# A change to a kernel

A Trainium2 kernel in Tile. Each change is traced through the code before it is run; then its result is given, and at the end why.

## The inputs

From the reference program:

~~~python
kernel_name = 'mk_macaron_d1_jaxref_r2_6da5e8'
~~~

The reference program's inputs, by name, type and shape:

~~~text
L0_attn_x: float32 [8, 1024, 512]
L0_attn_Wq: float32 [512, 512]
L0_attn_bq: float32 [512]
L0_attn_Wk: float32 [512, 512]
L0_attn_bk: float32 [512]
L0_attn_Wv: float32 [512, 512]
L0_attn_bv: float32 [512]
L0_attn_Wo: float32 [512, 512]
L0_attn_bo: float32 [512]
L0_ffn_w_router: float32 [512, 32]
L0_ffn_w_gate: float32 [32, 512, 512]
L0_ffn_w_up: float32 [32, 512, 512]
L0_ffn_w_down: float32 [32, 512, 512]
~~~

## The kernel

This version passes the check below. Parts that the changes do not touch are left out, as marked.

~~~python
import math
from contextlib import ExitStack
from types import SimpleNamespace
import numpy as np
import concourse.bass as bass
import concourse.tile as tile
from concourse import mybir
from concourse._compat import with_exitstack
from concourse.bass_types import dram_disjoint_views
from concourse.masks import make_identity, make_upper_triangular
F32 = mybir.dt.float32
I32 = mybir.dt.int32
BF16 = mybir.dt.bfloat16
AF = mybir.ActivationFunctionType
ALU = mybir.AluOpType
AX = mybir.AxisListType
PSUM = bass.MemoryType.PSUM
DRAM = bass.MemoryType.DRAM
P = 128
NHEAD = 16
HD = 32
EPS = 1e-5
CAPACITY_FACTOR = 1.25
G = 8
WAIT, PE, DVE = "wait", "pe", "dve"
def at_once(steps):
    while True:
        try:
            next(steps)
        except StopIteration as end:
            return end.value
def sorted_steps(widths):
    cuts = [r for r in range(len(widths)) if r == 0 or widths[r] != widths[r - 1]]
    return [(a, z, widths[a]) for a, z in zip(cuts, [*cuts[1:], len(widths)])]
class Block:
# ... lines 36 to 41 left out
        self.last = self.C - (self.NB - 1) * P
# ... lines 43 to 57 left out
    def constants(self, pool, w_router):
        nc = self.nc
        self.ident = pool.tile([P, P], F32, name="ident")
        make_identity(nc, self.ident)
        self.before = pool.tile([P, P], F32, name="before")
        make_upper_triangular(nc, self.before, val=1.0, diag=False)
        self.ones = pool.tile([P, P], F32, name="ones")
        nc.vector.memset(self.ones, 1.0)
        self.rev = pool.tile([P, G, self.E], F32, name="rev")
# ... lines 67 to 70 left out
        self.token = pool.tile([P, self.NT], F32, name="token")
# ... lines 72 to 75 left out
        self.w_router = pool.tile([P, self.KD, self.E], F32, name="w_router")
        nc.sync.dma_start(self.w_router, w_router.rearrange("(k p) e -> p k e", p=P))
        self.fold = pool.tile([P, self.E], F32, name="fold")
# ... lines 79 to 84 left out
        for n in (G // 2, G):
            self.going[n] = t = pool.tile([P, self.E, n + 1], F32, name=f"going{n}")
            nc.gpsimd.memset(t, 1.0)
            nc.gpsimd.memset(t[:, :, 0:1], 0.0)
        self.power = pool.tile([P, G], F32, name="power")
        nc.vector.memset(self.power, -0.5)
        NS, E, NB = self.NS, self.E, self.NB
        self.past, self.away, self.beyond = (
            pool.tile([P, self.NT], F32, name=name) for name in ("past", "away", "beyond")
        )
        for t, add in (
            (self.past, NS), (self.away, NS - E * P), (self.beyond, -self.T)
        ):
            nc.vector.tensor_scalar(t, self.token, float(add), None, ALU.add)
        R = NB * E
        self.own = pool.tile([R, E], F32, name="own")
        self.columns = pool.tile([R, R], F32, name="columns")
        self.number = pool.tile([E, 1], F32, name="number")
# ... lines 103 to 113 left out
        self.most = pool.tile([1, len(self.profiles) - 1, E], F32, name="most")
# ... lines 115 to 120 left out
        self.acts = [pool.tile([P, self.KF, self.C], F32, name=f"a{i}") for i in range(2)]
        for t in self.acts:
            nc.gpsimd.memset(t, 0.0)
    def stats(self, pool, mv, x):
        st = pool.tile([P, 6], F32, tag="bnst", bufs=4, name="st")
        self.nc.vector.bn_stats(st, x)
        self.nc.vector.bn_aggr(mv, st)
    def normalizing(self, pool, mv, to=None):
        nc, G = self.nc, mv.shape[1]
        r, n, r2, n2 = to or (
            pool.tile([P, G], F32, tag=name, name=name) for name in ("rstd", "nmr", "r2", "n2")
        )
        nc.vector.tensor_scalar(r, mv[:, :, 1], EPS, None, ALU.add)
        nc.gpsimd.tensor_tensor(r, r, self.power[:, 0:G], ALU.pow)
        yield WAIT, 2
        nc.vector.scalar_tensor_tensor(n, mv[:, :, 0], -1.0, r, ALU.mult, ALU.mult)
        nc.vector.tensor_scalar(r2, r, 0.5, 1.0, ALU.mult, ALU.add)
        nc.vector.tensor_scalar(n2, n, 0.5, None, ALU.mult)
        return r, n, r2, n2
    def normalize(self, h, x, by, j):
        r, n, _, _ = by
        self.nc.scalar.activation(
            h, x, AF.Identity, bias=n[:, j : j + 1], scale=r[:, j : j + 1]
        )
    def normalize_(self, h, x, by, j):
        r, n, _, _ = by
        self.nc.vector.tensor_scalar(
            h, x, r[:, j : j + 1], n[:, j : j + 1], ALU.mult, ALU.add
        )
    def rest(self, out, x, by, j, at=slice(0, P)):
        _, _, r2, n2 = by
        self.nc.vector.tensor_scalar(
            out, x, r2[at, j : j + 1], n2[at, j : j + 1], ALU.mult, ALU.add
        )
    def turned(self, psum, tag, x):
        tp = psum.tile([P, self.KD, P], F32, tag=tag, name="tp")
        for k in range(self.KD):
            self.nc.tensor.transpose(tp[:, k, :], x[:, k * P : (k + 1) * P], self.ident)
        return tp
    def transposed(self, psum, tag, out, x):
        self.copy(out, self.turned(psum, tag, x))
    def logits(self, hs, lg, pool, psum, tag, bufs=2, tags=None):
        xT = pool.tile([P, self.KD, 4 * P], F32, tag="xT", bufs=bufs, name="xT")
# ... lines 164 to 176 left out
        yield from self.routers(xT, lg, pool, psum, tag, bufs=1)
    def routers(self, xT, lg, pool, psum, tag, bufs, apart=False):
# ... lines 179 to 181 left out
        pl = psum.tile([P, 4 * P], F32, tag=tag, name="pl")
# ... lines 183 to 189 left out
        parts = pool.tile(
# ... lines 191 to 195 left out
        lp = psum.tile([P, 4, E], F32, tag=tag, name="lp")
# ... lines 197 to 206 left out
    ):
        nc, E, C, G = self.nc, self.E, self.C, lg.shape[1]
        rev = self.rev[:, 0:G, :]
        def wide(name):
            return pool.tile([P, G, E], F32, tag=name, bufs=2 if apart else 1, name=name)
        deep = 4 if apart else 2
        def narrow(name, dtype=F32, bufs=2):
            return pool.tile([P, G], dtype, tag=name, bufs=bufs, name=name)
        def over_e(x):
            return x.unsqueeze(2).to_broadcast([P, G, E])
        token = self.token[:, t0 : t0 + G]
        ex = wide("ex")
        taken = pool.tile(
# ... lines 220 to 223 left out
        row = pool.tile([P, G, 2], F32, tag="row", bufs=deep, name="row")
        yield DVE, 1.5
        nc.vector.tensor_reduce(mx, lg, AX.X, ALU.max)
        nc.vector.tensor_tensor(ex, lg, over_e(mx), ALU.subtract)
        nc.scalar.activation(ex, ex, AF.Exp)
        nc.vector.tensor_tensor(lg, lg, over_e(mx), ALU.is_equal)
        nc.vector.tensor_tensor(lg, lg, rev, ALU.mult)
        if apart:
            yield WAIT, 1
        yield DVE, 1.6
        nc.vector.tensor_reduce(m, lg, AX.X, ALU.max)
        nc.vector.tensor_tensor(oh, rev, over_e(m), ALU.is_equal)
        run = pool.tile([P, E, G + 1], F32, tag=f"run{G}", bufs=2, name="run")
        nc.vector.tensor_copy(taken[:, :, 0], carry)
        nc.vector.tensor_tensor_scan(
            run.rearrange("p e g -> p (e g)"),
            self.going[G].rearrange("p e g -> p (e g)"),
            taken.rearrange("p e g -> p (e g)"), 0.0, ALU.mult, ALU.add,
        )
        order = counted and counted(run[:, :, G])
        yield WAIT, 1
        yield PE, 1.2
        pp = psum.tile([P, E, G], F32, tag=tag, name="pp")
# ... lines 247 to 250 left out
        if apart:
            yield WAIT, 1
        nc.vector.tensor_tensor(lg, pp.rearrange("p e g -> p g e"), oh, ALU.mult)
        yield DVE, 1.2
        nc.vector.tensor_reduce(se, ex, AX.X, ALU.add)
        nc.vector.reciprocal(se, se)
        nc.vector.tensor_scalar(row[:, :, 1], se, 0.5, None, ALU.mult)
        nc.vector.tensor_copy(row[:, :, 0], token)
        pos, s, u = narrow("pos"), narrow("s"), narrow("u")
        slot = narrow("slot", I32, deep)
        nc.vector.tensor_reduce(pos, lg, AX.X, ALU.add)
        yield DVE, 1.5
        if order:
            at_once(order)
        tokens = slice(t0, t0 + G)
        nc.vector.tensor_scalar(u, pos, float(P), None, ALU.is_ge)
        for i in range(2, self.NB):
            nc.vector.scalar_tensor_tensor(u, pos, float(i * P), u, ALU.is_ge, ALU.add)
        nc.vector.scalar_tensor_tensor(s, m, float(-P), pos, ALU.mult, ALU.add)
        nc.vector.scalar_tensor_tensor(s, u, float((E - 1) * P), s, ALU.mult, ALU.add)
        nc.vector.tensor_tensor(s, s, self.away[:, tokens], ALU.subtract)
        nc.vector.scalar_tensor_tensor(s, pos, float(C), s, ALU.is_lt, ALU.mult)
        nc.vector.tensor_tensor(slot, s, self.past[:, tokens], ALU.add)
        if spare is not None:
# ... lines 275 to 288 left out
    def front(self, pool, psum, x, rest, spare, carry, table, ranked):
# ... lines 290 to 293 left out
        mv = pool.tile([P, NT, 2], F32, name="mv", bufs=1)
        r, n = (pool.tile([P, NT], F32, name=name, bufs=1) for name in ("rstd", "nmr"))
        xs, lgs, xTs, work = {}, {}, {}, []
        state = SimpleNamespace(carry=carry, next=0)
        def load(t):
            xs[t // 4] = xq = pool.tile([P, 4, D], F32, tag="xq", bufs=7, name="xq")
            n = 4 if t else 1
            for j in range(0, 4, n):
                nc.sync.dma_start(
                    xq[:, j : j + n, :],
                    x[(t + j) * P : (t + j + n) * P, :].rearrange("(j p) d -> p j d", p=P),
                )
        def tile_of(t):
            return xs[t // 4][:, t % 4, :]
        def scaled(g):
            at = slice(starts[g], starts[g] + sizes[g])
            return self.normalizing(
                pool, mv[:, at, :], (r[:, at], n[:, at], rest[0][:, at], rest[1][:, at])
            )
        def routed(g):
            def counted(counts):
                state.carry = counts
                state.next += 1
                if state.next == len(sizes):
                    return ranked(counts)
            while state.next < g:
                yield WAIT, 1
            yield from self.route(
                starts[g], lgs[g], pool, psum, "lp", state.carry, table, spare, True, counted
            )
        def products(t):
            g = group[t]
            lg, at = lgs[g], t // 4 * 4 - starts[g]
            yield from self.routers(
                xTs.pop(t // 4), lg[:, at : at + 4, :], pool, psum, "lp", bufs=2, apart=True
            )
            if t + 1 == starts[g] + sizes[g]:
                work.append(routed(g))
        def advance():
            for steps in list(work):
                try:
                    while (next(steps) or (WAIT,))[0] != WAIT:
                        pass
                except StopIteration:
                    work.remove(steps)
# ... lines 339 to 341 left out
        for i in range(-ahead, NT + 2):
            if 0 <= (t := i + soon) < NT:
                hs[t] = pool.tile([P, D], F32, tag="h", bufs=soon + 2, name="h")
# ... lines 345 to 351 left out
            if 0 <= i < NT:
                g = group[i]
                if i == starts[g]:
                    lgs[g] = pool.tile([P, sizes[g], E], F32, tag="lg", bufs=3, name="lg")
                if i % 4 == 0:
                    xTs[i // 4] = pool.tile([P, KD, 4 * P], F32, tag="xT", bufs=3, name="xT")
# ... lines 358 to 371 left out
    def sorted(self, pool, psum, tag, counts):
        nc, E, R = self.nc, self.E, self.NB * self.E
        keys, mine = pool.tile([R, E], F32, name="keys"), pool.tile([R, E], F32, name="mine")
        key, rank = pool.tile([R, 1], F32, name="key"), pool.tile([R, 1], F32, name="rank")
        matrix = pool.tile([R, R], F32, name="matrix")
        order, arm = pool.tile([1, E], I32, name="order"), pool.tile([1, 1], I32, name="arm")
        pc = psum.tile([P, E], F32, tag=tag, name="pc")
        nc.tensor.matmul(pc, self.ones, counts, start=True, stop=True)
        nc.vector.scalar_tensor_tensor(
            keys, pc[:R, :], float(E), self.rev[:R, 0, :], ALU.mult, ALU.add
        )
        nc.vector.tensor_tensor(mine, keys, self.own, ALU.mult)
        nc.vector.tensor_reduce(key, mine, AX.X, ALU.add)
        nc.vector.tensor_scalar(mine, keys, key, None, ALU.is_gt)
        nc.vector.tensor_reduce(rank, mine, AX.X, ALU.add)
        nc.vector.tensor_scalar(matrix, self.columns, rank, None, ALU.is_equal)
        def rest():
            pq = psum.tile([1, 2, E], F32, tag=tag, name="pq")
            for i, of in enumerate((self.number, key)):
                nc.tensor.matmul(
                    pq[:, i, :], of[0:E, :], matrix[0:E, 0:E], start=True, stop=True
                )
            yield
            n = len(self.profiles) - 1
            over = pool.tile([1, n, E], F32, name="over")
            some = pool.tile([1, n], F32, name="some")
            both = pool.tile([1, 1], F32, name="both")
            nc.vector.tensor_copy(order, pq[:, 0, :])
            for j in range(n):
                nc.vector.tensor_tensor(over[:, j, :], pq[:, 1, :], self.most[:, j, :], ALU.is_gt)
            nc.vector.tensor_reduce(some, over, AX.X, ALU.max)
            nc.vector.tensor_reduce(both, some, AX.X, ALU.add)
            nc.vector.tensor_copy(arm, both)
        return (matrix, order, arm), rest()
    def load(self, pool, order, r, weights, hold=None):
# ... lines 407 to 412 left out
        for name, w in zip(("wg", "wu", "wd"), weights):
            t = pool.tile([P, w.shape[1] // P, w.shape[2]], F32, tag=name, name=name)
# ... lines 415 to 419 left out
    def experts(self, table, ranks, src, dst, weights, loaded=None, others=None):
        nc, tc, E = self.nc, self.tc, self.E
        views = dram_disjoint_views(dst, E * self.NB + (self.NT if others else 0))
        F = mybir.EngineType
# ... lines 424 to 428 left out
        for i in tc.Switch(which, len(self.profiles)):
            widths = self.profiles[i]
            with (
                tc.tile_pool(name="ew", bufs=2) as wp,
                tc.tile_pool(name="ea", bufs=2) as ap,
                tc.tile_pool(name="eps", bufs=2, space=PSUM) as ps,
# ... lines 435 to 456 left out
class Expert:
    def __init__(self, s, pools, src, views, others=None):
        self.s, self.nc, self.others = s, s.nc, others
        self.wp, self.ap, self.ps = pools
        self.src, self.views = src, views
    def places(self, table, matrix):
        nc, s, ap, n = self.nc, self.s, self.ap, self.s.last
        E, R = s.E, s.NB * s.E
        self.come, self.go = (
            ap.tile([P, R], I32, tag=name, bufs=1, name=name) for name in ("come", "go")
        )
        ids, self.gates = (
            ap.tile([P, R], F32, tag=name, bufs=1, name=name) for name in ("ids", "gates")
        )
        self.matrix = matrix
        self.rows = rows = ap.tile([R, P, 2], F32, tag="slots", bufs=1, name="slots")
        nc.sync.dma_start(rows, table[0 : s.NS, :].rearrange("(r s) c -> r s c", s=P))
        nc.vector.tensor_copy(rows[R - E : R, n:P, :], rows[R - E : R, 0:n, :])
        for i, at in enumerate((ids, self.gates)):
            pt = self.ps.tile([P, R], F32, tag="tp", name="pt")
# ... lines 477 to 487 left out
    def parts(self, width):
        s = self.s
        return 1 if width <= (s.NB - 1) * P else 4 if width <= s.quarter else 2
    def quarters(self, widths):
# ... lines 492 to 497 left out
        last = slice(R - E, R)
        at = slice(R - E + few[0], R - E + few[-1] + 1)
        rows = ap.tile([R, 4, n * 2], F32, tag="four", bufs=1, name="four")
# ... lines 501 to 507 left out
        for i in range(2):
            pt = self.ps.tile([P, len(few)], F32, tag="tp", name="pt")
# ... lines 510 to 521 left out
    def begin(self, to):
        nc, s, ap = self.nc, self.s, self.ap
        to.mv = ap.tile([P, to.NB, 2], F32, tag="mv", name="mv")
        to.by = [
            ap.tile([P, to.NB], F32, tag=name, name=name) for name in ("rstd", "nmr", "r2", "n2")
        ]
        to.b = ap.tile([P, s.NB, s.D], F32, tag="b", name="b")
        to.bT = ap.tile([P, s.KD, s.C], F32, tag="bT", name="bT")
# ... lines 530 to 539 left out
        tps = [
            self.ps.tile([P, s.NB * P], F32, tag=tag, name="tp") for tag in ("tp", "up", "tp", "up")
        ]
        C = min(to.NB * P, s.C)
# ... lines 544 to 552 left out
    def gather(self, r, width):
        nc, s = self.nc, self.s
        NB = -(-width // P)
        x = self.ap.tile([P, s.NB, s.D], F32, tag="x", bufs=3, name="x")
        for i in range(NB):
            nc.gpsimd.indirect_dma_start(
                out=x[:, i, :], out_offset=None, in_=self.src,
                in_offset=bass.IndirectOffsetOnAxis(
                    ap=self.come[:, i * s.E + r : i * s.E + r + 1], axis=0
                ),
            )
        return SimpleNamespace(r=r, width=width, NB=NB, x=x)
    def fetch_others(self, r):
        s = self.s
        n = s.NT // s.E
        x = self.ap.tile([P, n, s.D], F32, tag="all", name="all")
        self.nc.sync.dma_start(
            x, self.src[r * n * P : (r + 1) * n * P, :].rearrange("(j p) d -> p j d", p=P)
        )
        return x
# ... lines 573 to 586 left out
    def measure(self, to):
        to.mv = self.ap.tile([P, to.NB, 2], F32, tag="mv", name="mv")
        for i in range(to.NB):
            self.s.stats(self.ap, to.mv[:, i, :], to.x[:, i, :])
        to.steps = self.s.normalizing(self.ap, to.mv)
        next(to.steps)
    def scales(self, to):
        to.by = at_once(to.steps)
    def normalize(self, to):
        to.b = self.ap.tile([P, self.s.NB, self.s.D], F32, tag="b", name="b")
        for i in range(to.NB):
            self.s.normalize(to.b[:, i, :], to.x[:, i, :], to.by, i)
    def rests(self, to):
# ... lines 600 to 602 left out
        if parts > 1:
            n, d = P // parts, s.D // parts
            to.rest = self.ap.tile([P, s.D // 2], F32, tag="rest", name="rest")
# ... lines 606 to 611 left out
    def transpose(self, to, ks):
        nc, s = self.nc, self.s
        C = min(to.NB * P, s.C)
        if 0 in ks:
            to.bT = self.ap.tile([P, s.KD, s.C], F32, tag="bT", name="bT")
        for k in ks:
            tp = self.ps.tile([P, to.NB * P], F32, tag="tp", name="tp")
            for i in range(to.NB):
                nc.tensor.transpose(
                    tp[:, i * P : (i + 1) * P], to.b[:, i, k * P : (k + 1) * P], s.ident
                )
            nc.vector.tensor_copy(to.bT[:, k, 0:C], tp[:, 0:C])
    def gated(self, to, f):
        nc, s, width = self.nc, self.s, to.width
        gp, up = (
            self.ps.tile([P, width], F32, tag=name, name=name) for name in ("gp", "up")
# ... lines 628 to 634 left out
        sg = self.ap.tile([P, s.C], F32, tag="sg", name="sg")
        nc.scalar.activation(sg[:, 0:width], gp, AF.Silu)
        return sg[:, 0:width], up
    def feed(self, now, following, after):
# ... lines 639 to 656 left out
        for i in range(now.NB):
            if following and i < 2:
                self.transpose(following, range(i * s.KD // 2, (i + 1) * s.KD // 2))
            yp = self.ps.tile([P, s.D], F32, tag="yp", name="yp")
            ys = self.ap.tile([P, s.D], F32, tag="ys", bufs=3, name="ys")
# ... lines 662 to 671 left out
            else:
# ... lines 673 to 680 left out
                nc.vector.scalar_tensor_tensor(
                    ys, yp[:, 0:part], gate, now.rest[:, 0:part], ALU.mult, ALU.add
                )
                to = to.rearrange("t (c d) -> (t c) d", c=parts)
            nc.gpsimd.indirect_dma_start(
                out=to, out_offset=bass.IndirectOffsetOnAxis(ap=index, axis=0),
                in_=ys, in_offset=None, bounds_check=to.shape[0] - 1, oob_is_err=False,
# ... lines 688 to 690 left out
    def __init__(self, take):
        self.take = take
    def tile(self, shape, dtype, tag=None, name=None):
        assert dtype == F32
        n = int(np.prod(shape[1:]))
        bank = self.take()[0 : shape[0], 0:n]
        if len(shape) == 2:
            return bank
        return bank.rearrange("p (a b) -> p a b", a=shape[1])
class Attention:
    SLOTS = 16
    def __init__(
        self, s, L, B, x1, x2, out, table, inverse, zero, ranking, weights, biases, cos, sin
    ):
# ... lines 705 to 713 left out
        self.tasks, self.behind, self.half, self.now = [], [], None, 0
        self.credit, self.biased = 0.0, False
        self.hT, self.w_qk, self.qk, self.v, self.oT = ({} for _ in range(5))
        self.mrow, self.over, self.mv, self.held, self.kept = ({} for _ in range(5))
        self.swapped, self.cross, self.until = {}, {}, {}
        self.roles, self.spare, self.loose, self.round = [0, 1, 2, 3], None, [], 0
        self.weighted = self.passed = 0
    def start(self, task, rank=2):
        entry = [task, None, 0, rank]
        self.queue(entry)
        self.advance(entry)
    def queue(self, entry):
        self.tasks.insert(sum(other[3] <= entry[3] for other in self.tasks), entry)
    def product(self):
        if entry := self.ready(PE):
            self.tasks.remove(entry)
            self.queue(entry)
            self.advance(entry)
    def advance(self, entry):
        try:
            kind, n = next(entry[0])
        except StopIteration:
            self.tasks.remove(entry)
            return
        entry[1:3] = (kind, self.now + n) if kind == WAIT else (kind, n)
    def ready(self, kind):
        for entry in self.tasks:
            if entry[1] == kind and (kind != WAIT or entry[2] <= self.now):
                return entry
        return None
    def step(self, share, most=2.4):
        self.credit = min(self.credit + share, max(share, most))
        for entry in list(self.tasks):
            while entry in self.tasks:
                if entry[1] == WAIT and entry[2] <= self.now:
                    self.advance(entry)
                elif entry[1] == DVE and self.credit >= entry[2]:
                    self.credit -= entry[2]
                    self.advance(entry)
                else:
                    break
    def finish(self):
        while self.tasks:
            self.now += 1
            self.step(100)
            while self.ready(PE):
                self.product()
    def pair(self, place):
        return self.places[place]
    def apart(self):
        past = {t.tensor.name: [] for t in self.places}
        for inst in self.nc.cur_bb.bb.instructions:
            places, others = {}, set()
            for o in (*getattr(inst, "outs", ()), *getattr(inst, "ins", ())):
                ap = getattr(o, "bass_ap", None)
                if ap is None:
                    continue
                if ap.tensor.name not in past:
                    others.add(ap.tensor.name)
                    continue
                bank = 1024 if ap.dtype == BF16 else 512
                at = ap.offset % (2 * bank)
                to = at + sum(step * (n - 1) for step, n in list(ap.ap)[1:])
                places.setdefault(ap.tensor.name, set()).update(
                    range(at // bank, to // bank + 1)
                )
            for name, banks in places.items():
                for other, there, along in past[name]:
                    if (
                        other.engine != inst.engine
                        and not banks & there
                        and not others & along
                    ):
# ... lines 787 to 791 left out
    def take(self):
        if self.spare is not None:
            return self.spare.pop(0)
        if not self.loose:
            t = self.pair(self.round % 4)
            self.round += 1
            self.loose = [t[:, 0, :], t[:, 1, :]]
        return self.loose.pop(0)
    def group(self, lo, hi, bank, tiled):
        self.piece = (lo, hi, bank, tiled)
        try:
            next(self.half)
        except StopIteration:
            self.half = None
    def whole(self, f):
        self.piece = (0, 512, self.take(), False)
        at_once(f())
    def chain(self, terms):
        lo, hi, acc, tiled = self.piece
        w = HD if tiled else P
        for i, (one, two) in enumerate(terms):
            for a in range(0, P, w):
                self.nc.tensor.matmul(
                    acc[a : a + w, lo:hi], one[:, a : a + w], two[:, lo:hi],
                    start=(i == 0), stop=(i == len(terms) - 1),
                )
        return lo, hi, acc
    def stage(self, top, sum_, fill, begin, whole=False):
        self.loose = []
        for i in range(self.SLOTS):
            self.now += 1
            self.scores(i, top, sum_)
            for rank, task in begin.get(i, ()):
                self.start(task, rank)
            b, d, a, c = self.roles
            side = self.pair(b if top and sum_ else d if top else c)
            weigh = i % 2 == 0 and self.behind
            first, second = (side[:, (i + n) % 2, :] for n in range(2))
            self.spare = [first]
# ... lines 831 to 835 left out
            if self.half:
                assert i not in fill
                self.group(P, 512, second, False)
            elif i in fill:
# ... lines 840 to 842 left out
                else:
                    self.group(0, P, second, bool(weigh))
            if not (top and sum_ or self.half or i in fill):
                self.spare.append(second)
            for _ in list(self.spare):
                self.product()
            self.step(2.0)
            self.roles = [d, a, b, c]
        self.spare = None
    def last_sums(self):
        if self.behind:
            self.weighed(self.take())
    def run(self):
        nc, tc = self.nc, self.tc
        F, KD = mybir.EngineType, self.KD
        with (
            tc.tile_pool(name="bw", bufs=1) as wp,
            tc.tile_pool(name="b", bufs=2) as pool,
            tc.tile_pool(name="bps", bufs=1, space=PSUM) as pairs,
        ):
            self.pool, self.pairs, self.psum = pool, pairs, Sides(self.take)
            self.places = [pairs.tile([P, 2, 512], F32, name=f"s{n}") for n in range(4)]
            self.constants(wp)
            with tc.manual_schedule(engines={F.PE, F.Activation, F.DVE, F.Pool}):
                self.s.copy = nc.vector.tensor_copy
                later = self.opening()
# ... lines 869 to 880 left out
                for f in self.output(b, 1):
                    self.whole(f)
                    self.now += 1
                    self.step(100)
                    self.product()
                self.start(self.finished(b, 1, self.ranked))
# ... lines 887 to 930 left out
    def following(self, b, c):
        return (b, c + 1) if c + 1 < self.KD else (b + 1, 0)
    def constants(self, wp):
        nc, s, KD, L = self.nc, self.s, self.KD, self.L
        bq, bk, bv, _ = self.biases
        self.cs, self.sn = (a.rearrange("p k c -> p (k c)")[:, 0:L] for a in s.acts)
        self.bias = wp.tile([P, 3, KD], F32, name="bias")
# ... lines 938 to 943 left out
        self.turn = self.pool.tile([P, P], F32, tag="xT", bufs=1, name="turn")
        half = HD // 2
# ... lines 946 to 948 left out
        self.ident16 = wp.tile([P, P], BF16, name="ident16")
        nc.vector.tensor_copy(self.ident16, s.ident)
        self.ones16 = wp.tile([P, P], BF16, name="ones16")
        nc.vector.memset(self.ones16, 1.0)
        self.pieces = [wp.tile([P, 4, 4, HD], BF16, name=f"pieces{i}") for i in range(2)]
        for t in self.pieces:
            nc.vector.memset(t, 0.0)
        self.bo16 = wp.tile([P, s.D], BF16, name="bo16")
        nc.gpsimd.memset(self.bo16, 0.0)
    def load(self, which):
        self.w_vo = self.pool.tile([P, self.KD, self.s.D], F32, tag="wvo", bufs=1, name="wvo")
        self.nc.sync.dma_start(
            self.w_vo, self.weights[which].rearrange("(k p) e -> p k e", p=P)
        )
    def loaded(self, which):
        self.load(which)
        if which == 3 and not self.biased:
            self.biased = True
            yield from self.output_bias()
    def output_bias(self):
        nc, pool, KD, D = self.nc, self.pool, self.KD, self.s.D
        bo = pool.tile([P, D], F32, tag="xr", name="bo")[0:1, :]
# ... lines 971 to 973 left out
        pb = self.psum.tile([P, D], F32, tag="m", name="pb")[0:1, :]
# ... lines 975 to 980 left out
        piece = pool.tile([P, D], BF16, tag="rs", name="piece")[0:1, :]
# ... lines 982 to 986 left out
    def prepare(self, b, half, later):
        nc, s, pool, D = self.nc, self.s, self.pool, self.s.D
        while half and (b, 0) not in self.there:
            yield WAIT, 1
        xs = []
        for j in range(4):
            t = b * self.LT + half * 4 + j
            x = pool.tile([P, D], F32, tag="xt", bufs=4, name="xt")
# ... lines 995 to 998 left out
        mv = pool.tile([P, 4, 2], F32, tag="mv", name="mv")
        for j, x in enumerate(xs):
            yield DVE, 0.9
            s.stats(pool, mv[:, j, :], x)
        yield DVE, 0.2
        by = yield from s.normalizing(pool, mv)
        yield WAIT, max(1, later + since - self.now)
        self.hT[b, half] = hT = pool.tile([P, self.KD, 4 * P], F32, tag="hT", bufs=3, name="hT")
        for j, x in enumerate(xs):
            yield DVE, 0.5
# ... lines 1009 to 1012 left out
    def opening(self):
        nc, s, pool, psum = self.nc, self.s, self.pool, self.psum
        def fetch(half):
            xs = []
            for j in range(4):
                t = half * 4 + j
                tag, bufs = (("xt", 4), ("oT", 10))[half]
                x = pool.tile([P, s.D], F32, tag=tag, bufs=bufs, name="xt")
                nc.sync.dma_start(x, self.x1[t * P : (t + 1) * P, :])
                xs.append(x)
            return xs
# ... lines 1024 to 1026 left out
        nc.sync.dma_start(self.cs, self.cos)
        nc.sync.dma_start(self.sn, self.sin)
        xs.append(fetch(1))
        bys, steps = [], []
        for half in range(2):
            mv = pool.tile([P, 4, 2], F32, tag="mv", name="mv")
            by = [
                pool.tile([P, 4], F32, tag=name, name=name) for name in ("rstd", "nmr", "r2", "n2")
            ]
            bys.append((mv, by))
            self.hT[0, half] = pool.tile(
                [P, self.KD, 4 * P], F32, tag="hT", bufs=3, name="hT"
            )
        def measure(half, j):
            mv, by = bys[half]
            at = slice(j, j + 1)
            s.stats(pool, mv[:, j, :], xs[half][j])
            steps.append(s.normalizing(pool, mv[:, at, :], [t[:, at] for t in by]))
            next(steps[-1])
            if len(steps) > 1:
                at_once(steps[-2])
        def normalize(half, j):
            x = xs[half][j]
            s.normalize(x, x, bys[half][1], j)
        def turn(half, j):
            tp = s.turned(psum, None, xs[half][j])
            copy = nc.vector.tensor_copy if j % 2 else nc.scalar.copy
            copy(self.hT[0, half][:, :, j * P : (j + 1) * P], tp)
# ... lines 1055 to 1081 left out
    def load_qk(self, which, b, c):
        if b == self.B:
            return
        self.w_qk[which, b, c] = w = self.pool.tile(
            [P, self.KD, P], F32, tag=f"w{which}", bufs=2 - which, name="wqk"
        )
        self.nc.sync.dma_start(
            w, self.weights[which][:, c * P : (c + 1) * P].rearrange("(k p) e -> p k e", p=P)
        )
    def project(self, b, c, first=False):
# ... lines 1092 to 1097 left out
        for which, n in ((0, 0), (1, 0), (1, 1), (0, 1)):
            def group(n=n, which=which):
                assert (b, n) in self.there, (b, c, n)
                if n == 0:
                    name = "qk"[which]
                    dst[which] = pool.tile([P, self.L], F32, tag=name, bufs=3, name=name)
                raw = pool.tile([P, 512], F32, tag="raw", name="raw")
# ... lines 1105 to 1127 left out
    def turned(self, dst, b, c, which, n, raw):
        nc, pool = self.nc, self.pool
        cols = slice(n * 512, (n + 1) * 512)
        yield WAIT, 1
        rot = self.psum.tile([P, 512], F32, tag=f"s{which}", name="rot")
        nc.tensor.matmul(rot, self.turn, raw, start=True, stop=True)
        away = pool.tile([P, 512], F32, tag="rot", name="rot")
        nc.vector.tensor_tensor(away, rot, self.sn[:, cols], ALU.mult)
        nc.gpsimd.tensor_tensor(raw, raw, self.cs[:, cols], ALU.mult)
        nc.vector.tensor_tensor(dst[:, cols], raw, away, ALU.add)
        yield from self.moved(dst, b, c, which, n)
    def moved(self, dst, b, c, which, n):
        nc, pool = self.nc, self.pool
        cols = slice(n * 512, (n + 1) * 512)
        if which == 0:
            while self.now < self.until.get(n, 0):
                yield WAIT, 1
            self.swapped[b, c, n] = t = pool.tile([P, 512], F32, tag="swapped", name="swapped")
            places = [(h, h ^ 1) for h in range(P // HD)]
        else:
            if n == 0:
                self.cross[b, c] = pool.tile([P, 512], F32, tag="cross", name="cross")
            t = self.cross[b, c]
            places = [(h ^ n, h ^ 1 ^ n) for h in (0, 2)]
        for to, of in places:
            nc.sync.dma_start(
                t[to * HD : (to + 1) * HD, :], dst[of * HD : (of + 1) * HD, cols]
            )
        self.done.add((b, c, which, n))
    def rotated(self, dst, b, c, which, n, raw):
        nc, pool = self.nc, self.pool
        cols = slice(n * 512, (n + 1) * 512)
        rot = pool.tile([P, 512], F32, tag="rot", name="rot")
        half = HD // 2
        for h in range(P // HD):
            a, m, z = h * HD, h * HD + half, (h + 1) * HD
            nc.sync.dma_start(rot[a:m, :], raw[m:z, :])
            nc.sync.dma_start(rot[m:z, :], raw[a:m, :])
        yield WAIT, 1
        nc.gpsimd.tensor_tensor(raw, raw, self.cs[:, cols], ALU.mult)
        yield WAIT, 1
        self.credit -= 1.3
        nc.vector.tensor_tensor(rot, rot, self.sn[:, cols], ALU.mult)
        nc.vector.tensor_tensor(dst[:, cols], raw, rot, ALU.add)
        yield from self.moved(dst, b, c, which, n)
    def values(self, b):
        nc, KD, D, LT = self.nc, self.KD, self.s.D, self.LT
        self.v[b] = {}
        work = []
        for t in range(LT):
            def group(t=t):
                v = self.pool.tile([P, D], F32, tag="v", bufs=12, name="v")
                hT, at = self.hT[b, t // 4], t % 4 * P
                while True:
                    lo, hi, acc = self.chain(
                        [(hT[:, k, at : at + P], self.w_vo[:, k, :]) for k in range(KD)]
                    )
                    nc.vector.tensor_copy(v[:, lo:hi], acc[:, lo:hi])
                    if hi == D:
                        break
                    yield
                self.v[b][t] = v
            work.append(group)
        return work
    def scores(self, i, top, sum_):
# ... lines 1193 to 1196 left out
        if sum_:
# ... lines 1198 to 1208 left out
            for pair, sb in sbs:
# ... lines 1210 to 1215 left out
                self.prs[pair] = pr = pool.tile([P, 2, 512], F32, tag="pr", bufs=6, name="pr")
# ... lines 1217 to 1221 left out
        if top:
            qa, ka = self.qk[top][0], self.qk[top][1]
            j, odd = divmod(i, 2)
            g, j = divmod(j, 4)
            assert {(*top, 0, g), (*top, 1, 0), (*top, 1, 1)} <= self.done, (top, i, self.tasks)
            if i % 8 == 0:
                self.held = {
                    name: pool.tile([P, 4, n], F32, tag=name, name=name)
                    for name, n in (("nm", 4), ("total0", 2), ("total2", 2))
                }
                self.until[g] = self.now + 8
            nm, se = self.held["nm"], {pair: self.held[f"total{pair}"] for pair in (0, 2)}
            at_q = slice(j * P, (j + 1) * P)
            own, swapped, cross = qa[:, g * 512 : (g + 1) * 512], self.swapped[(*top, g)], self.cross[top]
            tops = [(0, self.pair(at_a)), (2, self.pair(at_c))]
            for pair, sa in tops:
                for m in range(2):
                    at = heads[pair + m]
                    here = m == odd
                    nc.tensor.matmul(
                        sa[:, m, :], (own if here else swapped)[at, at_q],
                        ka[at, m * 512 : (m + 1) * 512] if here else cross[at, :],
                        start=True, stop=True,
                    )
            for pair, sa in tops:
                h = pair + odd
                flat = sa.rearrange("p m k -> p (m k)")
                nc.vector.tensor_reduce(nm[:, j, h : h + 1], flat, AX.X, ALU.max, negate=True)
            for pair, sa in tops:
                h = pair + odd
# ... lines 1252 to 1255 left out
            if i % 8 == 7:
                self.start(self.rows_of(*top, g, nm, se), rank=0)
    def rows_of(self, b, c, g, nm, se):
        nc, pool = self.nc, self.pool
        yield WAIT, 1
        yield DVE, 1.2
        over = pool.tile([P, 4, 4], F32, tag="sum", name="sum")
        for pair, total in se.items():
            nc.vector.reciprocal(over[:, :, pair : pair + 2], total)
        p, m = self.pieces[g], nm
        for i in range(3):
            nc.vector.tensor_copy(p[:, :, :, i], m)
            if i < 2:
                nc.vector.tensor_tensor(nm, m, p[:, :, :, i], ALU.subtract)
        yield WAIT, 1
        yield PE, 0.7
        bank = self.psum.tile([P, 512], F32, name="tp16")
        tp = bank[:, 0:256].bitcast(BF16).rearrange("p (t q) -> p t q", t=4)
        for t in range(4):
            nc.tensor.transpose(
                tp[:, t, :], p[:, t, :, :].rearrange("p h d -> p (h d)"), self.ident16
            )
        nc.tensor.transpose(
            bank[0:16, 256:384], over.rearrange("p t h -> p (t h)"), self.s.ident
        )
        self.mrow[b, c, g] = row = pool.tile([P, 512], BF16, tag="mrow", name="mrow")
        nc.vector.tensor_copy(row, tp.rearrange("p t q -> p (t q)"))
        few = pool.tile([16, P], F32, tag="few", bufs=1, name="few")
        nc.vector.tensor_copy(few, bank[0:16, 256:384])
        kept = self.inverse[g]
        nc.sync.dma_start(kept.rearrange("h (t q) -> t h q", q=P), few)
        yield WAIT, 8
        self.over[b, c, g] = d = pool.tile([P, 512], F32, tag="d", name="d")
        for h in range(4):
            nc.sync.dma_start(
                d[h * HD : (h + 1) * HD, :], kept[h : h + 1, :].partition_broadcast(HD)
            )
    def weighed(self, po):
# ... lines 1294 to 1304 left out
        if t == 0:
            self.oT[b, c, n] = oT = self.pool.tile([P, 512], F32, tag="oT", bufs=10, name="oT")
# ... lines 1307 to 1310 left out
        if t + len(behind) == LT:
            nc.gpsimd.tensor_tensor(oT, oT, self.over[b, c, n], ALU.mult)
    def output(self, b, half):
        nc, pool, KD, D = self.nc, self.pool, self.KD, self.s.D
        last = b == self.B - 1
        kept = self.kept[half] = []
        work = []
        for j in range(4):
            def group(j=j):
                if j == 0:
                    self.mv[b, half] = pool.tile([P, 4, 2], F32, tag="mv3", name="mv3")
                t = b * self.LT + half * 4 + j
                tag, bufs = ("xt", 4) if last and not half else ("oT", 10) if last else ("xr", 2)
                x = pool.tile([P, D], F32, tag=tag, bufs=bufs, name="xr")
                kept.append(x)
# ... lines 1326 to 1329 left out
                ]
                while True:
                    lo, hi, acc = self.chain(terms)
                    nc.vector.tensor_tensor(x[:, lo:hi], x[:, lo:hi], acc[:, lo:hi], ALU.add)
# ... lines 1334 to 1337 left out
                self.start(self.measured(self.mv[b, half][:, j, :], x), rank=1)
            work.append(group)
        return work
    def measured(self, mv, x):
        yield DVE, 0.9
        self.s.stats(self.pool, mv, x)
    def ranked(self, counts):
        self.ranks, steps = self.s.sorted(self.ranking, self.psum, "m", counts)
        return steps
    def finished(self, b, half, counted=None):
        nc, s, pool, D = self.nc, self.s, self.pool, self.s.D
        last = b == self.B - 1
        while not last and self.passed < b * 2 + half:
            yield WAIT, 1
        yield DVE, 0.2
        by = yield from s.normalizing(pool, self.mv[b, half])
        first = b * self.LT + half * 4
        def fetch(j):
            x = pool.tile([P, D], F32, tag="h3", name="h3")
            nc.sync.dma_start(x, self.x2[(first + j) * P : (first + j + 1) * P, :])
            return x
        def put(j, x, apply):
            rest = pool.tile([P, D], F32, tag="rs", name="rs")
            apply(rest, x)
            nc.sync.dma_start(self.out[(first + j) * P : (first + j + 1) * P, :], rest)
        def rows():
            xs = [fetch(0)]
            yield WAIT, 2
            for j in range(4):
                if j < 3:
                    xs.append(fetch(j + 1))
                yield DVE, 1.0
                put(j, xs[j], lambda rest, x: s.rest(rest, x, by, j))
                s.normalize_(xs[j], xs[j], by, j)
                yield xs[j]
        def put_kept(j):
            _, _, r2, n2 = by
            put(
                j, self.kept[half][j], lambda rest, x: nc.scalar.activation(
                    rest, x, AF.Identity, bias=n2[:, j : j + 1], scale=r2[:, j : j + 1]
                )
            )
        def last_rows():
            while self.weighted < half:
                yield WAIT, 1
            hs = []
            for j, x in enumerate(self.kept[half]):
                tag, bufs = ("xt", 4) if half else ("h3", 2)
                h = pool.tile([P, D], F32, tag=tag, bufs=bufs, name="h3")
                (s.normalize_ if half and j % 2 else s.normalize)(h, x, by, j)
                hs.append(h)
                if not half:
                    put_kept(j)
                    yield h
            if half:
                yield from hs
        lg = pool.tile([P, 4, s.E], F32, tag="lg", name="lg")
        yield from s.logits(
            last_rows() if last else rows(), lg, pool, self.psum, "m", bufs=1,
            tags=("s0", "s1", "s2", "po") if last and half else ("m",) * 4 if last else None,
        )
        self.passed += 1
        self.weighted += last
        while self.routed < b * 2 + half:
            yield WAIT, 1
        self.carry = yield from s.route(
            first, lg, pool, self.psum, "m", self.carry, self.table, counted=counted
        )
        self.routed += 1
        if last and half:
            for j in range(4):
                put_kept(j)
# ... lines 1410 to 1413 left out
):
    nc = tc.nc
    B, L, D = x.shape
    E, _, F = w_gate.shape
    T = B * L
    s = Block(nc, tc, T, D, E, F)
    NT, NG = s.NT, s.NT // G
    dram = ctx.enter_context(tc.tile_pool(name="dram", bufs=1, space=DRAM))
    x1 = nc.dram_tensor("first_rows", [T, D], F32, kind="Internal").ap()
    x2 = dram.tile([T, D], F32, name="x2")
    tables = [dram.tile([s.NS + T, 2], F32, name=f"table{i}") for i in range(2)]
    inverse = [dram.tile([P // HD, 512], F32, name=f"inverse{i}") for i in range(2)]
    const = ctx.enter_context(tc.tile_pool(name="const", bufs=1))
    s.constants(const, w_router)
    zero = const.tile([P, E], F32, name="zero")
    nc.vector.memset(zero, 0.0)
    rest = [const.tile([P, NT], F32, name=f"rest{i}") for i in range(2)]
    spare = const.tile([P, NT], I32, name="spare")
    weights = (w_gate, w_up, w_down)
    ranking = ctx.enter_context(tc.tile_pool(name="ranking", bufs=1))
    xf = x.rearrange("b l d -> (b l) d")
    of = out.rearrange("b l d -> (b l) d")
    F_ = mybir.EngineType
    first = ExitStack()
    et = first.enter_context(tc.tile_pool(name="et", bufs=1))
    with (
        tc.tile_pool(name="a", bufs=2) as pool,
        tc.tile_pool(name="aps", bufs=4, space=PSUM) as psum,
        tc.manual_schedule(engines={F_.PE, F_.Activation, F_.DVE, F_.Pool}),
    ):
        none = pool.tile([P, s.NS // P, 2], F32, tag="none", bufs=1, name="none")
# ... lines 1445 to 1451 left out
        def ranked(counts):
            found, steps = s.sorted(ranking, psum, "lp", counts)
            ranks.extend(found)
            return steps
# ... lines 1456 to 1465 left out
def rope(L):
    f = np.float32
    inv = f(1.0) / np.power(f(10000.0), np.arange(0, HD, 2, dtype=f) / f(HD))
    freqs = inv[:, None] * np.arange(L, dtype=f)[None, :]
    c, s = np.cos(freqs).astype(f), np.sin(freqs).astype(f)
    return np.tile(np.concatenate([c, c]), (P // HD, 1)), np.tile(
        np.concatenate([-s, s]), (P // HD, 1)
    )
def kernel(**inputs):
# ... lines 1475 to 1487 left out
    for name, a in given.items():
        a = np.ascontiguousarray(a)
        arrays[f"in_{name}"] = a
        args[name] = nc.dram_tensor(
            f"in_{name}", a.shape, mybir.dt.from_np(a.dtype), kind="ExternalInput"
        ).ap()
    out = nc.dram_tensor("out", x.shape, F32, kind="ExternalOutput").ap()
# ... lines 1495 to 1499 left out
~~~

## The check

Each version is built for the chip and then run in the instruction-level simulator with its race detector on. The run must end, and the outputs must be finite and agree with the reference within bounds. A version can fail by a data race, a semaphore race, a deadlock, NaN or inf, wrong values, a read of memory that it has not written, or a refusal by the build. The simulator fills memory that was never written with NaN and refuses most reads of bytes that still belong to an earlier tile. Tile gives a tile its slot at its first write; tiles of one tag take their slots in the order in which the code first writes them, while other ready work may be reordered; a deadlock over slots is found when the kernel is built.

## Change 1, to the kernel above

~~~diff
--- before.py
+++ after.py
@@ -222,7 +222,7 @@
         oh = taken[:, :, 1 : G + 1].rearrange("p e g -> p g e")
         mx, se, m = narrow("mx"), narrow("se"), narrow("m")
         row = pool.tile([P, G, 2], F32, tag="row", bufs=deep, name="row")
-        yield DVE, 1.5
+        yield DVE, 1.2
         nc.vector.tensor_reduce(mx, lg, AX.X, ALU.max)
         nc.vector.tensor_tensor(ex, lg, over_e(mx), ALU.subtract)
         nc.scalar.activation(ex, ex, AF.Exp)
@@ -230,7 +230,7 @@
         nc.vector.tensor_tensor(lg, lg, rev, ALU.mult)
         if apart:
             yield WAIT, 1
-        yield DVE, 1.6
+        yield DVE, 1.4
         nc.vector.tensor_reduce(m, lg, AX.X, ALU.max)
         nc.vector.tensor_tensor(oh, rev, over_e(m), ALU.is_equal)
         run = pool.tile([P, E, G + 1], F32, tag=f"run{G}", bufs=2, name="run")
@@ -715,7 +715,7 @@
         self.credit, self.biased = 0.0, False
         self.hT, self.w_qk, self.qk, self.v, self.oT = ({} for _ in range(5))
         self.mrow, self.over, self.mv, self.held, self.kept = ({} for _ in range(5))
-        self.swapped, self.cross, self.until = {}, {}, {}
+        self.swapped, self.cross, self.until, self.known = {}, {}, {}, {}
         self.roles, self.spare, self.loose, self.round = [0, 1, 2, 3], None, [], 0
         self.weighted = self.passed = 0
     def start(self, task, rank=2):
@@ -741,8 +741,8 @@
             if entry[1] == kind and (kind != WAIT or entry[2] <= self.now):
                 return entry
         return None
-    def step(self, share, most=2.4):
-        self.credit = min(self.credit + share, max(share, most))
+    def step(self, share):
+        self.credit = min(self.credit + share, share)
         for entry in list(self.tasks):
             while entry in self.tasks:
                 if entry[1] == WAIT and entry[2] <= self.now:
@@ -846,7 +846,7 @@
                 self.spare.append(second)
             for _ in list(self.spare):
                 self.product()
-            self.step(2.0)
+            self.step(3.0 if not top else 1.2 if i % 2 else 2.0)
             self.roles = [d, a, b, c]
         self.spare = None
     def last_sums(self):
@@ -1005,7 +1005,7 @@
         yield WAIT, max(1, later + since - self.now)
         self.hT[b, half] = hT = pool.tile([P, self.KD, 4 * P], F32, tag="hT", bufs=3, name="hT")
         for j, x in enumerate(xs):
-            yield DVE, 0.5
+            yield DVE, 0.6
             s.normalize_(x, x, by, j)
             yield PE, 0.6
             s.transposed(self.psum, "m", hT[:, :, j * P : (j + 1) * P], x)
@@ -1165,10 +1165,8 @@
             nc.sync.dma_start(rot[m:z, :], raw[a:m, :])
         yield WAIT, 1
         nc.gpsimd.tensor_tensor(raw, raw, self.cs[:, cols], ALU.mult)
-        yield WAIT, 1
-        self.credit -= 1.3
-        nc.vector.tensor_tensor(rot, rot, self.sn[:, cols], ALU.mult)
-        nc.vector.tensor_tensor(dst[:, cols], raw, rot, ALU.add)
+        nc.gpsimd.tensor_tensor(rot, rot, self.sn[:, cols], ALU.mult)
+        nc.gpsimd.tensor_tensor(dst[:, cols], raw, rot, ALU.add)
         yield from self.moved(dst, b, c, which, n)
     def values(self, b):
         nc, KD, D, LT = self.nc, self.KD, self.s.D, self.LT
@@ -1257,8 +1255,8 @@
                 self.start(self.rows_of(*top, g, nm, se), rank=0)
     def rows_of(self, b, c, g, nm, se):
         nc, pool = self.nc, self.pool
-        yield WAIT, 1
-        yield DVE, 1.2
+        yield WAIT, 2
+        yield DVE, 1.4
         over = pool.tile([P, 4, 4], F32, tag="sum", name="sum")
         for pair, total in se.items():
             nc.vector.reciprocal(over[:, :, pair : pair + 2], total)
@@ -1335,19 +1333,20 @@
                         break
                     yield
                 nc.sync.dma_start(self.x2[t * P : (t + 1) * P, :], x)
-                self.start(self.measured(self.mv[b, half][:, j, :], x), rank=1)
+                self.start(self.measured(b, half, j, x), rank=1)
             work.append(group)
         return work
-    def measured(self, mv, x):
+    def measured(self, b, half, j, x):
         yield DVE, 0.9
-        self.s.stats(self.pool, mv, x)
+        self.s.stats(self.pool, self.mv[b, half][:, j, :], x)
+        self.known[b, half] = self.known.get((b, half), 0) + 1
     def ranked(self, counts):
         self.ranks, steps = self.s.sorted(self.ranking, self.psum, "m", counts)
         return steps
     def finished(self, b, half, counted=None):
         nc, s, pool, D = self.nc, self.s, self.pool, self.s.D
         last = b == self.B - 1
-        while not last and self.passed < b * 2 + half:
+        while not last and self.passed < b * 2 + half or self.known.get((b, half), 0) < 4:
             yield WAIT, 1
         yield DVE, 0.2
         by = yield from s.normalizing(pool, self.mv[b, half])
@@ -1366,7 +1365,7 @@
             for j in range(4):
                 if j < 3:
                     xs.append(fetch(j + 1))
-                yield DVE, 1.0
+                yield DVE, 1.2
                 put(j, xs[j], lambda rest, x: s.rest(rest, x, by, j))
                 s.normalize_(xs[j], xs[j], by, j)
                 yield xs[j]
~~~

### Trace

1. The hunks in order.
- `route`: DVE costs fall from 1.5 to 1.2 and from 1.6 to 1.4. The instructions are unchanged.
- `__init__`: gains `self.known = {}`.
- `step`: loses `most`; credit is now capped at `share`.
- `stage`: passes 3.0 without `top`, otherwise 2.0 on even `i` and 1.2 on odd.
- `prepare`: normalize cost goes from 0.5 to 0.6.
- `rotated`: a `yield WAIT, 1` and the 1.3 debit go. The multiply by `sn` and the add into `dst` move from VectorE to GpSimd (tags rot, raw, q, k).
- `rows_of`: WAIT 1 becomes 2, and DVE 1.2 becomes 1.4 (tags nm, total, sum, mrow, few, d).
- `measured`: takes keys, looks up `self.mv` late, and counts in `known`.
- `finished`: also waits for `known` to reach 4.
- `rows` inside `finished`: 1.0 becomes 1.2.
- No shape, tag or buffer count changes.

2. Name unpacking: four names against `{}, {}, {}, {}`, which matches. `known` is written in `measured` with `.get(..., 0) + 1` and read in `finished` with `.get(..., 0)`, so a missing key cannot raise.

3. Printed callers of `step`: `finish` uses `self.step(100)`, `run` prints `self.step(100)`, and `stage` passes one value. No printed call passes `most`. Calls in left-out lines cannot be seen.

4. Can a task starve because credit is no longer saved? `min(credit + share, share)` equals `share` for any credit of at least zero. Credit only falls after `self.credit >= entry[2]`, and the one printed debit outside that test is deleted, so it stays nonnegative. The slots with `top` give 2.0, 1.2, 2.0, 1.2. Printed costs are 0.2, 0.6, 0.9, 1.2, 1.4 and 1.5. The largest, 1.5, fits an even slot, and 1.2 fits an odd slot by exact equality. `else: break` leaves only the inner while, so cheaper tasks behind still run. No printed cost is unpayable.

5. Does the total shrink enough to break an assertion? A stage has 16 slots. Before, it supplied 32 minus 1.3 for each of four projections, or 26.8. Now it supplies 8 × 3.2 = 25.6 with no such debit, and 48 without `top`. Two `rows_of` take 2.8, and one `prepare` takes 4 × 0.9 + 0.2 + 4 × 0.6 = 6.2. One `finished` takes 0.2 + 4 × 1.2 plus the route costs 1.2 + 1.4 + 1.2 + 1.5, together 10.3. Four `measured` take 3.6. The sum is 22.9, inside 25.6 even if all met in one stage. The starting slots are in left-out lines, so the assertion on `self.there` is not fully closed; the budget shows no shortage.

6. `rows_of` timing, g = 0. It starts inside `scores` at i = 7. WAIT 2 matures in the step of i = 9. DVE 1.4 exceeds 1.2 there, so it runs at i = 10. WAIT 1 matures at i = 11, and the product comes at i = 12 or 13, creating `mrow`. WAIT 8 then puts the broadcast DMAs near i = 4 or 5 of the next stage. For g = 1 the start is i = 15. The vector part falls at i = 2 of the next stage, the product at 4 or 5, and the broadcast near 12 or 13. Each half of a sum stage spans eight slots if it mirrors `top`, so g = 1 would be wanted from slot 8 and its `over` near slot 15. The lines of `scores` and `weighed` that fix this are left out. On that layout the margins stay positive.

7. Slot reuse around that delay. `held` has two buffers. The g = 0 set is reallocated at i = 0 of the next stage, and its last read is at i = 10. The g = 1 set is reallocated at i = 8 of the next stage, and its last read is at i = 2. `few` has one buffer and a use every eight slots. `pieces[g]` is reused sixteen slots later. The DRAM `inverse[g]` is written near 12 and read eight slots later, before its next write at sixteen.

8. New operands on GpSimd. `rot` and `raw` are SBUF tiles from `pool`, `self.sn` is a view of `s.acts` in `const`, and `dst` is `pool.tile([P, self.L], ...)`. None is PSUM, which the Trainium skill's PSUM page forbids to GpSimd. All are F32, [128, 512] wide.

9. Ordering of the new chain. The first multiply rewrites `raw` after the eight DMAs have read it. The second needs those DMAs' writes to `rot`. The add reads both products. The overview of GPSIMD warns that consecutive Pool instructions do not order different cores; here every operand is on the same partitions, so core k reads its own results, and Tile still adds waits for tracked accesses. The DMAs of `moved` read `dst` through the tile, across partitions, and so depend on the add.

10. Is there a cycle from Pool waiting on the rot DMAs? Those DMAs need only `raw`, produced earlier, and the slot of an older `rot`, whose readers precede on Pool (or on VectorE in `turned`). Later `pow` and `over` products are delayed but feed none of these DMAs. The removed WAIT separated only trace positions; the data wait belongs to Tile.

11. `moved` now runs one slot earlier. Could a new `swapped` need its slot while the old one is still in use? `while self.now < self.until.get(n, 0)` still holds it, with `self.until[g] = self.now + 8` set at i = 0 and 8. That covers all eight reading slots. `cross` has two buffers, and q and k have three, the same rotation as before; a one-slot shift needs a boundary only `project` and `run` could show.

12. Residual tiles tagged "xr" have two buffers. Output group j + 2 rewrites the slot that `measured(j)` reads. With VectorE in manual order, a late `stats` would deadlock. With pieces 0:128 and 128:512 a group takes two slots, so about four lie between. `measured` has rank 1 at 0.9: a rank 0 `rows_of` may leave 0.6 in an even slot, but the next odd slot offers 1.2. With only rank 0 ahead of it, it lands within two slots.

13. Does the wait on `known` end? Each of four groups starts one `measured`, which adds one. In `finish`, step(100) serves them all. The late lookup finds the key set at j == 0. The condition parses as (not last and passed short) or known short, as needed, and also stops `normalizing` from reading unfilled `mv` columns. `mv3` has two buffers, and its third use belongs to the next batch.

14. Weighing. No certain fault appears. The least certain places are the build-time assertions and slot rotations that depend on left-out schedule lines; a miss there would be a refusal or a deadlock. The riskiest new access is the GpSimd add into `dst`, closed by its SBUF placement and by the tracked dependency of the DMAs in `moved`. The forecast is that the version passes.

Verdict before the run: it passes the check (chance of passing: 75 in 100).

### Result

The version passed the check.

## Why change 1 passed

A near version read memory that it had not written, or went out of bounds:

~~~text
RuntimeError: Attempt to read data for sbuf tensor mv3_25713 (id: 3585) accessed memory that's partially uninitialized
~~~

From that version to this one:

~~~diff
--- before.py
+++ after.py
@@ -716,5 +716,5 @@
         self.hT, self.w_qk, self.qk, self.v, self.oT = ({} for _ in range(5))
         self.mrow, self.over, self.mv, self.held, self.kept = ({} for _ in range(5))
-        self.swapped, self.cross, self.until = {}, {}, {}
+        self.swapped, self.cross, self.until, self.known = {}, {}, {}, {}
         self.roles, self.spare, self.loose, self.round = [0, 1, 2, 3], None, [], 0
         self.weighted = self.passed = 0
@@ -847,5 +847,5 @@
             for _ in list(self.spare):
                 self.product()
-            self.step(1.2 if i % 2 else 2.0)
+            self.step(3.0 if not top else 1.2 if i % 2 else 2.0)
             self.roles = [d, a, b, c]
         self.spare = None
@@ -1334,10 +1334,11 @@
                     yield
                 nc.sync.dma_start(self.x2[t * P : (t + 1) * P, :], x)
-                self.start(self.measured(self.mv[b, half][:, j, :], x), rank=1)
+                self.start(self.measured(b, half, j, x), rank=1)
             work.append(group)
         return work
-    def measured(self, mv, x):
+    def measured(self, b, half, j, x):
         yield DVE, 0.9
-        self.s.stats(self.pool, mv, x)
+        self.s.stats(self.pool, self.mv[b, half][:, j, :], x)
+        self.known[b, half] = self.known.get((b, half), 0) + 1
     def ranked(self, counts):
         self.ranks, steps = self.s.sorted(self.ranking, self.psum, "m", counts)
@@ -1346,5 +1347,5 @@
         nc, s, pool, D = self.nc, self.s, self.pool, self.s.D
         last = b == self.B - 1
-        while not last and self.passed < b * 2 + half:
+        while not last and self.passed < b * 2 + half or self.known.get((b, half), 0) < 4:
             yield WAIT, 1
         yield DVE, 0.2
~~~

The place most easily broken is `finished`. Its `s.normalizing(pool, self.mv[b, half])` reads all four columns of `mv3`, and each column is written only when a `measured` task reaches `s.stats`. Emission order comes from the credit rule in the code. In `step`, `else: break` leaves only the inner loop, so a task behind can be served when one ahead does not fit. At a share of 1.2, one statistics step (0.9) leaves 0.3. A `measured` (0.9) behind it cannot pay, but `yield DVE, 0.2` in `finished` can, and `normalizing` is then emitted before the last statistics. Rank 1 ahead of rank 2 does not prevent this.

The near version had no count and gave every stage `1.2 if i % 2 else 2.0`. Its message names `mv3` as partially uninitialized, which fits a missing column. Which column was missing, and in which slot of the stage the read was emitted, is not printed.

The deciding line here is `or self.known.get((b, half), 0) < 4`. `known` rises only after `s.stats` is emitted, so all four writes precede the read in program order, and Tile then orders them. The 3.0 share without `top` only makes delay rarer. The earlier kernel had no count either. Likely its share of 2.0, with leftover credit kept up to 2.4, served each `measured` in time.

On a chip. No chip run of this version is shown, and a pass in the simulator leaves that open.

The trace in hindsight. The forecast was right. Step 13 decided it: the wait "stops `normalizing` from reading unfilled `mv` columns", which is the near version's fault. Step 4 had the mechanism ("cheaper tasks behind still run") but did not join it to 0.9 against 0.2.
Step 5, "the budget shows no shortage": 25.6 is only a ceiling, because `min(self.credit + share, share)` discards leftovers. Its 22.9 adds up, but it does not show that the tasks fit.
Step 14, "The riskiest new access is the GpSimd add into `dst`": the `mv3` read was riskier. The near diff leaves `rotated` alone.
Steps 5, 6, 11 and 12 rested on left-out lines. The pass settles their assertion, rotation and deadlock doubts for this build only.

To carry over. When a change to a hand-written scheduler's credit or costs can let a cheap task pass a dearer one, check that each consumer counts its producers' writes instead of relying on queue rank.
